# A change to a kernel

A Trainium2 kernel in raw Bass. Each change is traced through the code before it is run; then its result is given, and at the end why.

## The inputs

From the reference program:

~~~python
kernel_name = 'mk_vit_tower_cls_d1_tok_img768_r4_08d37b'
~~~

The reference program's inputs, by name, type and shape:

~~~text
x: float32 [16, 3, 96, 96]
cls_tok: float32 [1, 1, 192]
L0_tok_W: float32 [192, 768]
L0_tok_b: float32 [192]
L0_tok_ln_w: float32 [192]
L0_tok_ln_b: float32 [192]
L0_attn_down_W: float32 [192, 96]
L0_attn_down_b: float32 [96]
L0_attn_up_W: float32 [96, 192]
L0_attn_up_b: float32 [192]
L0_attn_f_in_W: float32 [96, 384]
L0_attn_f_conv_w: float32 [192, 4]
L0_attn_f_conv_b: float32 [192]
L0_attn_f_xproj_W: float32 [192, 56]
L0_attn_f_dt_W: float32 [24, 192]
L0_attn_f_dt_b: float32 [192]
L0_attn_f_A_log: float32 [192, 16]
L0_attn_f_D: float32 [192]
L0_attn_f_out_W: float32 [192, 96]
L0_attn_f_ln_g: float32 [96]
L0_attn_f_ln_b: float32 [96]
L0_attn_b_in_W: float32 [96, 384]
L0_attn_b_conv_w: float32 [192, 4]
L0_attn_b_conv_b: float32 [192]
L0_attn_b_xproj_W: float32 [192, 56]
L0_attn_b_dt_W: float32 [24, 192]
L0_attn_b_dt_b: float32 [192]
L0_attn_b_A_log: float32 [192, 16]
L0_attn_b_D: float32 [192]
L0_attn_b_out_W: float32 [192, 96]
L0_attn_b_ln_g: float32 [96]
L0_attn_b_ln_b: float32 [96]
L0_ffn_Wg: float32 [192, 8]
L0_ffn_W1: float32 [8, 192, 1024]
L0_ffn_W2: float32 [8, 512, 192]
~~~

## The kernel

This version passes the check below. Parts that the changes do not touch are left out, as marked.

~~~python
from contextlib import ExitStack
import numpy as np
import concourse.bass as bass
from concourse import mybir
ALU = mybir.AluOpType
ACT = mybir.ActivationFunctionType
AX = mybir.AxisListType
F32 = mybir.dt.float32
BF16 = mybir.dt.bfloat16
F16 = mybir.dt.float16
U32 = mybir.dt.uint32
P = 128
IMAGES, PATCH, SIDE = 16, 16, 6
SEQ = SIDE * SIDE + 1
N = IMAGES * SEQ
HALF = N // 2
TILES = -(-N // P)
NP_ = TILES * P
D = 192
DK = D // 2
PIX = 3 * PATCH * PATCH
PK = PIX // P
BN = 96
DI = 192
CH = 2 * DI
CC = CH // P
NS, TAPS, R = 16, 4, 24
E, TOP, H = 8, 2, 512
CAP = int(1.2 * N / E)
HC = H // P
KSLOTS = E * CAP
SLOTS = TOP * KSLOTS
EPS = 1e-5
SPLIT = 1024.0
QUADS = NS // 4
SEL = CC * NS
DT_BANK = (2, 0, 4)
DROP = 4096.0
C_W, C_B, C_DTB, C_D, C_A = 0, TAPS, TAPS + 1, TAPS + 2, TAPS + 3
CPAR = C_A + NS
R_TB, R_LW, R_UB, R_G = 0, D, 2 * D, 3 * D
RPAR = R_G + 2 * BN
W_DOWN, W_XS, W_Z, W_UP, W_G = 0, 2 * BN, 2 * BN + CH, 2 * BN + 2 * CH, 2 * BN + 2 * CH + D
W96 = W_G + 2 * E
K_PATCH, K_REV, K_CMP, K_BASE, K_TOK = np.cumsum([0, TILES, E, TILES * E, TILES]).tolist()
KCON = K_TOK + TILES
EXT = 3
XB, XC, XDT = 0, 2 * NS, 4 * NS
XROWS = XDT + 2 * R
def vit_mamba_moe(nc, a):
    with ExitStack() as ctx:
        def sb(name, shape, dt=F32):
            return ctx.enter_context(nc.sbuf_tensor(name, shape, dt))
        def sem(name):
            return ctx.enter_context(nc.semaphore(name))
# ... lines 56 to 58 left out
        rowp = sb("rowp", [P, RPAR])
# ... lines 60 to 65 left out
        outw = sb("outw", [P, CC, BN])
# ... lines 67 to 73 left out
        stats = sb("stats", [P, TILES, 2, 6])
        mv = sb("mv", [P, TILES, 2, 2])
        veps = sb("veps", [P, TILES, 2])
        halfpow = sb("halfpow", [P, TILES, 2])
        rst = sb("rst", [P, TILES, 2])
        h0 = sb("h0", [P, TILES, D])
# ... lines 80 to 106 left out
        yn = zn
# ... lines 108 to 140 left out
        ps = ctx.enter_context(nc.psum_tensor("ps", [P, 8, 512], F32))
        def halves(b):
            return ps[:, b:b + 2, 0:HALF]
        def split(ap):
            return ap.rearrange("p (s c) -> p s c", s=2)
        def img(ap, lo, hi):
            return ap.rearrange("p (i t) -> p i t", t=SEQ)[:, :, lo:hi]
# ... lines 148 to 158 left out
        s_v = sem("vector_chain")
        s_a = sem("scalar_chain")
        s_idle = sem("idle_operand_ready")
        s_var = sem("variance_ready")
# ... lines 163 to 188 left out
        s_lg = sem("log_done")
        s_relu = sem("relu_done")
        s_dt = sem("dt_ready")
        s_midc = sem("middle_part_of_C")
        s_loc = sem("low_part_of_C")
        s_du = sem("du_ready")
        s_aexp = sem("A_exponential")
        s_nA = sem("negA_ready")
        s_zero = sem("borders_zeroed")
        s_uD = sem("uD_ready")
        s_ysb = sem("y_copied")
        s_B = [sem(f"B_in_psum{i}") for i in range(2)]
        s_C = [sem(f"C_in_psum{i}") for i in range(2)]
        s_Bs = [sem(f"B_copied{i}") for i in range(2)]
        s_dA = [sem(f"dA_ready{i}") for i in range(2)]
        s_dbu = [sem(f"dBu_ready{i}") for i in range(4)]
        s_scan = [sem(f"scan_done{i}") for i in range(2)]
        s_hc = [sem(f"hC_ready{i}") for i in range(2)]
        s_acc = [sem(f"hC_summed{i}") for i in range(2)]
        s_gate = sem("y_gated")
        s_gr = sem("y_reversed")
        s_o = sem("mixer_out_in_psum")
        s_yc = sem("backward_centred")
        s_yb = sem("backward_scaled")
        s_yn = sem("mixer_normed")
        s_yt = sem("y_transposed")
        s_ytc = sem("yT_ready")
        s_up = sem("up_in_psum")
        s_x2 = sem("ffn_input_ready")
        s_xt = sem("ffn_input_transposed")
        s_xtc = sem("ffn_input_T_ready")
        s_lgp = sem("logits_in_psum")
        s_m = sem("score_gap_ready")
        s_em = sem("score_exp_ready")
        s_oh = sem("onehot_ready")
        s_pos = sem("positions_in_psum")
        s_disp = sem("dispatch_tiles")
        s_xh = sem("xhi_ready")
        s_xrr = sem("xrest_ready")
        s_xl = sem("xlo_ready")
        s_g = sem("gathered_in_psum")
        s_gc = [sem(f"gathered_copied{k}") for k in range(2)]
        s_w1 = [sem(f"up_weights{i}") for i in range(2)]
        s_w2 = [sem(f"down_weights{i}") for i in range(2)]
        s_hp = [sem(f"hidden_in_psum{i}") for i in range(2)]
# ... lines 234 to 249 left out
        def _(sp):
# ... lines 251 to 255 left out
            sp.dma_start(sel[:], a["sel"]).then_inc(s_sel, 16)
            sp.dma_start(outw[:], a["outw"]).then_inc(s_late, 16)
            sp.dma_start(tri[:], a["tri"]).then_inc(s_route, 16)
            sp.dma_start(ones[:], a["ones"]).then_inc(s_route, 16)
# ... lines 260 to 265 left out
            sp.dma_start(a["out"][N:, :].rearrange("(k c) d -> c k d", k=TOP), zrow[:].rearrange("c (k d) -> c k d", k=TOP)).then_inc(s_fill, 16)
            sp.wait_ge(s_var, 5)
            for t in range(TILES):
                rows = min(P, N - t * P)
                sp.dma_start(a["out"][t * P:t * P + rows, :], h0[0:rows, t, :]).then_inc(s_fill, 16)
            def load_up(e, slot, done):
                sp.wait_ge(s_hp[1], done)
                sp.dma_start(w1s[slot][:], a["W1"][bass.ds(e, 1)].rearrange("o p k h -> (o p) k h")).then_inc(s_w1[slot], 16)
            def load_down(e, slot, uses):
                sp.wait_ge(s_yec[slot], (uses + 1) * TOP)
                sp.dma_start(w2s[slot][:], a["W2"][bass.ds(e, 1)].rearrange("o p k h -> (o p) k h")).then_inc(s_w2[slot], 16)
# ... lines 277 to 285 left out
        def _(pool):
# ... lines 287 to 290 left out
            nc.gpsimd.memset(xlo[:, :, D:D + 1], 0.0).then_inc(s_ext, 1)
            def rstd(n, d=0):
                pool.wait_ge(s_var, n)
                nc.gpsimd.tensor_scalar(veps[:, :, d], mv[:, :, d, 1], EPS, None, ALU.add).then_inc(s_ve, 1)
                pool.wait_ge(s_ve, n)
                nc.gpsimd.tensor_tensor(rst[:, :, d], veps[:, :, d], halfpow[:, :, d], ALU.pow).then_inc(s_rs, 1)
            nc.gpsimd.memset(halfpow[:], -0.5).then_inc(s_hp5, 1)
            pool.wait_ge(s_hp5, 1)
            rstd(1)
            rstd(2)
            for c in range(CC):
                pool.wait_ge(s_u, c + 1)
                nc.gpsimd.tensor_scalar(uD[:, c, :], u[:, c, :], chanp[:, c, C_D:C_D + 1], None, ALU.mult).then_inc(s_uD, 1)
            pool.wait_ge(s_uD, CC)
            pool.wait_ge(s_midc, 1)
            nc.gpsimd.tensor_tensor(cparts[4 * NS:6 * NS, :], bcr[XC:XDT, :], cparts[2 * NS:4 * NS, :], ALU.subtract).then_inc(s_loc, 1)
            pool.wait_ge(s_loc, 1)
            def pool_quad(c, q):
                for i in range(4):
                    pool.wait_ge(s_Bs[i % 2], q * 2 + (c * 8 + i // 2 + 1))
                    nc.gpsimd.tensor_tensor(dBu[i], du[:, c, :], Bs[i % 2][:], ALU.mult).then_inc(s_dbu[i], 1)
            for i in range(4):
                pool.sem_inc(s_dbu[i], 1)
            for c in range(CC):
                pool.wait_ge(s_du, c + 1)
                if c == 0:
                    with pool.Fori(0, QUADS) as q:
                        pool_quad(c, q)
                    pool.wait_ge(s_lg, CC)
                    nc.gpsimd.memset(gR[:, :, N:], 0.0).then_inc(s_zero, 1)
                else:
                    with pool.Fori(0, QUADS - 1) as q:
                        pool_quad(c, q)
                    if c == 1:
                        pool.wait_ge(s_sz, CC)
                        pool.wait_ge(s_ysb, 1)
                        nc.gpsimd.tensor_tensor(g[:, 0, 0:N], ysb, sz[:, 0, :], ALU.mult).then_inc(s_gate, 1)
                    pool_quad(c, QUADS - 1)
            pool.wait_ge(s_ysb, 2)
            nc.gpsimd.tensor_tensor(g[:, 1, 0:N], ysb, sz[:, 1, :], ALU.mult).then_inc(s_gate, 1)
            nc.gpsimd.tensor_tensor(gR[:, 0, 0:N][:, ::-1], ysb, sz[:, 1, :], ALU.mult).then_inc(s_gate, 1)
            rstd(3, 1)
            rstd(4, 0)
            rstd(5)
            for i in range(2):
                pool.sem_inc(s_yfree[i], 1)
            pool.wait_ge(s_ic, 1)
            number = info[:].rearrange("c (b x) -> c b x", x=EXT)[:, :, 0]
            nc.gpsimd.tensor_scalar(empty[:], number, 0.0, None, ALU.is_equal).then_inc(s_dest, 1)
            nc.gpsimd.tensor_scalar(dest[:], number, SPLIT, -1.0, ALU.mult, ALU.add).then_inc(s_dest, 1)
            pool.wait_ge(s_dump, 16)
            pool.wait_ge(s_dest, 2)
            nc.gpsimd.tensor_tensor(empty[:], empty[:], dump[:], ALU.mult).then_inc(s_dest, 1)
            pool.wait_ge(s_dest, 3)
            nc.gpsimd.tensor_tensor(dest[:], dest[:], empty[:], ALU.add).then_inc(s_dest, 1)
            pool.wait_ge(s_dest, 4)
            nc.gpsimd.tensor_copy(destu[:], dest[:]).then_inc(s_dest, 1)
            pool.wait_ge(s_dest, 5)
            pool.wait_ge(s_fill, 16 * (TILES + 1))
            for e in range(E):
                if e > 0:
                    pool.wait_ge(s_yst[(e - 1) % 2], 16 * TOP * ((e - 1) // 2 + 1))
                    pool.sem_inc(s_yfree[(e - 1) % 2], 1)
                for k in range(TOP):
# ... lines 355 to 361 left out
        def _(act):
            chain = [0]
            def link(ins):
                chain[0] += 1
                ins.then_inc(s_a, 1)
                act.wait_ge(s_a, chain[0])
            for k in range(PK):
                act.dma_start(tokW[:, k, :], a["tokW"][:, k, :]).then_inc(s_px[k], 16)
            act.dma_start(rowp[:], a["rowp"].broadcast_to([P, RPAR])).then_inc(s_par, 16)
            act.dma_start(kcon[:], a["kcon"]).then_inc(s_par, 16)
            act.dma_start(w96[:], a["w96"]).then_inc(s_w96, 16)
# ... lines 373 to 376 left out
            act.wait_ge(s_zt, 3)
            nc.scalar.activation(znT[:, 512:1024], ps[0:DK, 6, :], ACT.Copy).then_inc(s_ztc, 1)
            nc.scalar.activation(znT[:, 1024:1280], ps[0:DK, 7, 0:256], ACT.Copy).then_inc(s_ztc, 1)
            act.wait_ge(s_hf, 1)
            nc.scalar.activation(hR[:], hF[:, ::-1], ACT.Copy).then_inc(s_hr, 1)
            act.wait_ge(s_hw, 1)
            for c in range(CC):
                act.wait_ge(s_xs, c + 1)
                link(nc.scalar.activation(split(xs[:, c, :]), halves(2 * c + 2), ACT.Copy))
                nc.scalar.activation(xc[:, c, :], xs[:, c, :], ACT.Identity, bias=halfw[:, c, TAPS:TAPS + 1],
                                     scale=halfw[:, c, TAPS - 1:TAPS]).then_inc(s_xc0, 1)
            for c in range(CC):
                act.wait_ge(s_xc, c + 1)
                nc.scalar.activation(th[:, c, :], xc[:, c, :], ACT.Tanh).then_inc(s_th, 1)
                act.wait_ge(s_zp, c + 1)
                nc.scalar.activation(split(sz[:, c, :]), halves(2 * c), ACT.Tanh, scale=0.5)
                nc.scalar.activation(split(zs[:, c, :]), halves(2 * c), ACT.Copy).then_inc(s_zth, 1)
            act.preload_act_table_set("natural_log_exp_and_others")
            nc.scalar.activation(negA[:].rearrange("p (c n) -> p c n", c=CC), chanp[:, :, C_A:C_A + NS], ACT.Exp).then_inc(s_aexp, 1)
            act.wait_ge(s_xp, 1)
            nc.scalar.activation(split(xdt[XDT:XROWS, :]), ps[XDT:XROWS, 6:8, 0:HALF], ACT.Copy).then_inc(s_xdt, 1)
            nc.scalar.activation(split(bparts[2 * NS:4 * NS, :]), ps[XB:XC, 6:8, 0:HALF], ACT.Copy).then_inc(s_hi, 1)
            nc.scalar.activation(split(cparts[0:2 * NS, :]), ps[XC:XDT, 6:8, 0:HALF], ACT.Copy).then_inc(s_hi, 1)
            def log1p_exp(c):
                act.wait_ge(s_ab, c + 1)
                link(nc.scalar.activation(ex[:, c, :], ab[:, c, :], ACT.Exp, scale=-1.0))
                nc.scalar.activation(lg[:, c, :], ex[:, c, :], ACT.Ln, bias=1.0).then_inc(s_lg, 1)
            for c in range(CC):
                act.wait_ge(s_dtp, c + 1)
                nc.scalar.activation(split(ab[:, c, :]), halves(DT_BANK[c]), ACT.Abs, bias=chanp[:, c, C_DTB:C_DTB + 1]).then_inc(s_ab, 1)
                if c == 0:
                    act.wait_ge(s_r1, 1)
                    nc.scalar.activation(bparts[0:2 * NS, :], bcr[XB:XC, :], ACT.Copy).then_inc(s_mid, 1)
                    log1p_exp(0)
            for c in range(1, CC):
# ... lines 412 to 414 left out
            def copy_b(slot, uses):
                act.wait_ge(s_B[slot], uses)
                nc.scalar.activation(split(Bs[slot][:]), halves(2), ACT.Copy).then_inc(s_Bs[slot], 1)
            def act_quad(c, q, copies, mid=None):
                for pair in range(2):
                    for i in range(2):
                        act.wait_ge(s_scan[i], q * 2 + (c * 8 + pair + 1))
                        nc.scalar.activation(img(dA[i][:], 1, SEQ), img(dt[:, c, :], 1, SEQ), ACT.Exp,
                                             scale=negA[:, bass.ds(q * 4 + (c * NS + 2 * pair + i), 1)]).then_inc(s_dA[i], 1)
                        if 2 * pair + i < copies:
                            act.wait_ge(s_dbu[2 * pair + i], q + (c * QUADS + 2))
                            copy_b(i, q * 2 + (c * 8 + pair + 2))
                    if pair == 0 and mid:
                        mid()
            def copy_y(c):
                for i in range(2):
                    act.wait_ge(s_acc[i], 8 * (c + 1) + 1)
                if c > 0:
                    act.wait_ge(s_gate, c)
                nc.scalar.activation(split(ysb), halves(0), ACT.Copy, scale=0.5).then_inc(s_ysb, 1)
            copy_b(0, 1)
            copy_b(1, 1)
            for c in range(CC):
                act.wait_ge(s_dt, c + 1)
                if c > 0:
                    act_quad(c, 0, 4, lambda: copy_y(c - 1))
                with act.Fori(min(c, 1), QUADS - (c == CC - 1)) as q:
                    act_quad(c, q, 4)
            act_quad(CC - 1, QUADS - 1, 2)
            act.preload_act_table_set("exp_and_others")
            act.wait_ge(s_rs, 3)
            act.wait_ge(s_yc, 1)
            for t in range(TILES):
                nc.scalar.activation(yn[:, t, BN:2 * BN], yn[:, t, BN:2 * BN], ACT.Copy, scale=rst[:, t, 1:2]).then_inc(s_yb, 1)
            act.wait_ge(s_yt, 4)
            nc.scalar.activation(yT[:, 0:512], ps[0:BN, 6, :], ACT.Identity, bias=bsum[:, 0:1]).then_inc(s_ytc, 1)
            act.wait_ge(s_yt, TILES)
            nc.scalar.activation(yT[:, 512:640], ps[0:BN, 7, 0:128], ACT.Identity, bias=bsum[:, 0:1]).then_inc(s_ytc, 1)
            act.wait_ge(s_xt, 3)
            nc.scalar.activation(xfT[:, 512:1024], ps[0:DK, 6, :], ACT.Copy).then_inc(s_xtc, 1)
            nc.scalar.activation(xfT[:, 1024:1280], ps[0:DK, 7, 0:256], ACT.Copy).then_inc(s_xtc, 1)
            nc.scalar.activation(xhi[:, :, 0:D], zn[:], ACT.Copy, scale=SPLIT).then_inc(s_xh, 1)
            act.wait_ge(s_m, 1)
            nc.scalar.activation(em[:], dm[:], ACT.Exp).then_inc(s_em, 1)
            act.wait_ge(s_xrr, 1)
            nc.scalar.activation(xlo[:, :, 0:D], xr[:], ACT.Copy).then_inc(s_xl, 1)
            for q in range(4):
                act.wait_ge(s_g, 2 * q + 1)
                cols = slice(q * SLOTS // 4, (q + 1) * SLOTS // 4)
                nc.scalar.activation(xgT[0:DK, 0, cols], ps[0:DK, 4 + 2 * (q % 2), 0:SLOTS // 4], ACT.Copy,
                                     scale=1.0 / SPLIT).then_inc(s_gc[0], 1)
            for i in range(2):
                act.sem_inc(s_yec[i], TOP)
            def gate_tanh(j, i):
                for s in range(2):
                    act.wait_ge(s_hp[s], j * 2 + (i + 1))
                    act.wait_ge(s_hg[s], j * 2 + (i + 1))
                    nc.scalar.activation(thg[s][:], ps[:, 2 * s:2 * s + 2, 2 * CAP:4 * CAP], ACT.Tanh,
                                         scale=0.5).then_inc(s_ht[s], 1)
            def copy_out(j, i):
                act.wait_ge(s_yfree[i], j + 1)
                for k in range(TOP):
                    act.wait_ge(s_ye[i], j * TOP + (TOP + k + 1))
                    nc.scalar.activation(ye[i][:, k, :], ps[0:CAP, 4 + 2 * k + i, 0:D], ACT.Copy,
                                         scale=info[:, bass.ds(j * (2 * EXT) + ((k * E + i) * EXT + 1 + k), 1)]).then_inc(s_yec[i], 1)
            gate_tanh(0, 0)
            act.wait_ge(s_info, 1)
            nc.scalar.activation(info[:], ps[0:CAP, 6, 0:TOP * E * EXT], ACT.Copy).then_inc(s_ic, 1)
            act.wait_ge(s_ic, 1)
            with act.Fori(0, E // 2 - 1) as j:
                gate_tanh(j, 1)
                copy_out(j, 0)
                gate_tanh(j + 1, 0)
                copy_out(j, 1)
            gate_tanh(E // 2 - 1, 1)
            copy_out(E // 2 - 1, 0)
            copy_out(E // 2 - 1, 1)
        @block.vector
        def _(dve):
            chain = [0]
            V = nc.vector
            V.memset(idle[:], 0.0).then_inc(s_idle, 1)
            def link(ins):
                chain[0] += 1
                ins.then_inc(s_v, 1)
                dve.wait_ge(s_v, chain[0])
            def step(ins):
                chain[0] += 1
                ins.then_inc(s_v, 1)
                return chain[0]
            def settle():
                dve.wait_ge(s_v, chain[0])
            def moments(cols, src, ready):
                for t in range(TILES):
                    ready(t)
                    for d in range(cols):
                        step(V.bn_stats(stats[:, t, d, :], src(t, d)))
                settle()
                for d in reversed(range(cols)):
                    for t in range(TILES):
                        last = V.bn_aggr(mv[:, t, d, :], stats[:, t, d, :])
                    last.then_inc(s_var, 1)
            dve.wait_ge(s_par, 48)
            done = []
            for t in range(TILES):
                dve.wait_ge(s_y, t + 1)
                done.append(step(V.scalar_tensor_tensor(h0[:, t, :], rowp[:, R_TB:R_TB + D], kcon[:, K_PATCH + t:K_PATCH + t + 1],
                                                        ps[:, t, 0:D], ALU.mult, ALU.add)))
            moments(1, lambda t, d: h0[:, t, :], lambda t: dve.wait_ge(s_v, done[t]))
            dve.wait_ge(s_var, 1)
            for t in range(TILES):
                step(V.scalar_tensor_tensor(h0[:, t, :], h0[:, t, :], mv[:, t, 0, 0:1], rowp[:, R_LW:R_LW + D], ALU.subtract, ALU.mult))
            settle()
            dve.wait_ge(s_rs, 1)
            done = [step(V.scalar_tensor_tensor(h0[:, t, :], h0[:, t, :], rst[:, t, 0:1], base[:, t, :], ALU.mult, ALU.add))
                    for t in range(TILES)]
            moments(1, lambda t, d: h0[:, t, :], lambda t: dve.wait_ge(s_v, done[t]))
            dve.wait_ge(s_var, 2)
            dve.wait_ge(s_rs, 2)
            for t in range(TILES):
                V.tensor_scalar(zn[:, t, :], h0[:, t, :], mv[:, t, 0, 0:1], rst[:, t, 0:1],
                                ALU.subtract, ALU.mult).then_inc(s_zn, 1)
            dve.wait_ge(s_zn, TILES)
            step(V.tensor_tensor(h0[:], h0[:], rowp[:, None, R_UB:R_UB + D].broadcast_to([P, TILES, D]), ALU.add))
            dve.wait_ge(s_zt, 1)
            V.tensor_copy(znT[:, 0:512], ps[0:DK, 5, :]).then_inc(s_ztc, 1)
            dve.wait_ge(s_chp, 16)
            V.tensor_scalar(halfw[:], chanp[:, :, 0:TAPS + 1], 0.5, None, ALU.mult).then_inc(s_hw, 1)
            dve.wait_ge(s_w96, 32)
            step(V.tensor_tensor(bsum[:], col96[:, 1:2], col96[:, 2:3], ALU.add))
            dve.wait_ge(s_h, 1)
            V.tensor_scalar(split(hF[:]), ps[0:BN, 0:2, 0:HALF], col96[:, 0:1], None, ALU.add).then_inc(s_hf, 1)
            dve.wait_ge(s_hw, 1)
            def silu_u(c):
                dve.wait_ge(s_th, c + 1)
                V.scalar_tensor_tensor(u[:, c, :], th[:, c, :], 1.0, xc[:, c, :], ALU.add, ALU.mult).then_inc(s_u, 1)
            done = [0] * CC
            for c, k in ((0, 1), (0, 2), (1, 1), (0, 3), (1, 2), (2, 1), (1, 3), (2, 2), (2, 3)):
                if k == 1:
                    dve.wait_ge(s_xc0, c + 1)
                else:
                    dve.wait_ge(s_v, done[c])
                o = img(xc[:, c, :], k, SEQ)
                ins = V.scalar_tensor_tensor(o, img(xs[:, c, :], 0, SEQ - k), halfw[:, c, TAPS - 1 - k:TAPS - k], o,
                                             ALU.mult, ALU.add)
                if k < TAPS - 1:
                    done[c] = step(ins)
                else:
                    ins.then_inc(s_xc, 1)
            for c in range(CC):
                silu_u(c)
# ... lines 566 to 568 left out
            dve.wait_ge(s_hi, 1)
            V.tensor_tensor(split(bcr[XB:XC, :]), ps[XB:XC, 6:8, 0:HALF], split(bparts[2 * NS:4 * NS, :]), ALU.subtract).then_inc(s_r1, 1)
            dve.wait_ge(s_hi, 2)
            V.tensor_tensor(split(bcr[XC:XDT, :]), ps[XC:XDT, 6:8, 0:HALF], split(cparts[0:2 * NS, :]), ALU.subtract).then_inc(s_r1, 1)
            dve.wait_ge(s_aexp, 1)
            V.tensor_scalar(negA[:], negA[:], -1.0, None, ALU.mult).then_inc(s_nA, 1)
            dve.wait_ge(s_r1, 2)
            V.tensor_copy(cparts[2 * NS:4 * NS, :], bcr[XC:XDT, :]).then_inc(s_midc, 1)
            def step_size(c):
                dve.wait_ge(s_relu, c + 1)
                dve.wait_ge(s_lg, c + 1)
                V.tensor_tensor(dt[:, c, :], dt[:, c, :], lg[:, c, :], ALU.add).then_inc(s_dt, 1)
                dve.wait_ge(s_dt, c + 1)
                V.tensor_tensor(du[:, c, :], dt[:, c, :], u[:, c, :], ALU.mult).then_inc(s_du, 1)
            for c in range(CC):
                dve.wait_ge(s_ab, c + 1)
                V.tensor_scalar(split(dt[:, c, :]), halves(DT_BANK[c]), chanp[:, c, C_DTB:C_DTB + 1], 0.0, ALU.add, ALU.max).then_inc(s_relu, 1)
                if c == 0:
                    dve.wait_ge(s_mid, 1)
                    V.tensor_tensor(bparts[4 * NS:6 * NS, :], bcr[XB:XC, :], bparts[0:2 * NS, :], ALU.subtract).then_inc(s_lo, 1)
                    step_size(0)
            for c in range(1, CC):
# ... lines 591 to 596 left out
                for pair in range(2):
                    uses = q * 2 + (c * 8 + pair)
                    for i in range(2):
                        dve.wait_ge(s_dA[i], uses + 1)
                        dve.wait_ge(s_dbu[2 * pair + i], q + (c * QUADS + 2))
                        dve.wait_ge(s_hc[i], uses + 1)
                        V.tensor_tensor_scan(hs[i][:], dA[i][:], dBu[2 * pair + i], 0.0, ALU.mult, ALU.add).then_inc(s_scan[i], 1)
                    for i in range(2):
                        dve.wait_ge(s_C[i], uses + 1)
                        dve.wait_ge(s_acc[i], uses + 1)
                        dve.wait_ge(s_scan[i], uses + 2)
                        V.tensor_tensor(split(hc[i][:]), split(hs[i][:]), halves(4 + 2 * i), ALU.mult).then_inc(s_hc[i], 1)
            for c in range(CC):
                with dve.Fori(0, QUADS) as q:
                    dve_quad(c, q)
            dve.wait_ge(s_sz, CC)
            dve.wait_ge(s_zero, 4)
            for i in range(2):
                dve.wait_ge(s_acc[i], 8 * CC + 1)
            V.scalar_tensor_tensor(split(gR[:, 1, 0:N][:, ::-1]), halves(0), 0.5, split(sz[:, 2, :]),
                                   ALU.mult, ALU.mult).then_inc(s_gr, 1)
            o_of = lambda t, d: ps[:, t // 2 * 2 + d, (t % 2) * BN:(t % 2 + 1) * BN]
            moments(2, o_of, lambda t: dve.wait_ge(s_o, min(t // 2 * 2 + 2, TILES)))
            dve.wait_ge(s_var, 4)
            for d in (1, 0):
                for t in range(TILES):
                    ins = V.scalar_tensor_tensor(yn[:, t, d * BN:(d + 1) * BN], o_of(t, d), mv[:, t, d, 0:1],
                                                 rowp[:, R_G + d * BN:R_G + (d + 1) * BN], ALU.subtract, ALU.mult)
                    if d == 0 or t < TILES - 1:
                        step(ins)
                    else:
                        ins.then_inc(s_yc, 1)
            settle()
            dve.wait_ge(s_rs, 4)
            for t in range(TILES):
                dve.wait_ge(s_yb, t + 1)
                V.scalar_tensor_tensor(yn[:, t, 0:BN], yn[:, t, 0:BN], rst[:, t, 0:1], yn[:, t, BN:2 * BN],
                                       ALU.mult, ALU.add).then_inc(s_yn, 1)
            done = []
            for t in range(TILES):
                dve.wait_ge(s_up, min(t // 2 * 2 + 2, TILES))
                done.append(step(V.tensor_tensor(h0[:, t, :], h0[:, t, :], ps[:, t // 2, (t % 2) * D:(t % 2 + 1) * D], ALU.add)))
            moments(1, lambda t, d: h0[:, t, :], lambda t: dve.wait_ge(s_v, done[t]))
            dve.wait_ge(s_var, 5)
            dve.wait_ge(s_rs, 5)
            for t in range(TILES):
                V.tensor_scalar(zn[:, t, :], h0[:, t, :], mv[:, t, 0, 0:1], rst[:, t, 0:1],
                                ALU.subtract, ALU.mult).then_inc(s_x2, 1)
            dve.wait_ge(s_xt, 1)
            V.tensor_copy(xfT[:, 0:512], ps[0:DK, 5, :]).then_inc(s_xtc, 1)
            dve.wait_ge(s_xh, 1)
            V.scalar_tensor_tensor(xr[:], zn[:], SPLIT, xhi[:, :, 0:D], ALU.mult, ALU.subtract).then_inc(s_xrr, 1)
            rev = kcon[:, None, K_REV:K_REV + E].broadcast_to([P, TILES, E])
            cmp = kcon[:, K_CMP:K_CMP + TILES * E].rearrange("p (t e) -> p t e", e=E)
            lgt = ps[:, 4, 0:TILES * E].rearrange("p (t e) -> p t e", e=E)
            dve.wait_ge(s_lgp, 1)
            for k in range(TOP):
                src = (lgt, lg2[:])[k]
                link(V.tensor_reduce(mx[:, k, :], src, AX.X, ALU.max))
                link(V.tensor_tensor(key[:], src, mx[:, k, :].rearrange("p (t o) -> p t o", o=1).broadcast_to([P, TILES, E]), ALU.is_equal))
                link(V.tensor_tensor(key[:], key[:], rev, ALU.mult))
                link(V.tensor_reduce(km[:, :, k], key[:], AX.X, ALU.max))
                ins = V.tensor_tensor(ohb[:, :, k, :], cmp, km[:, :, k:k + 1].broadcast_to([P, TILES, E]), ALU.is_equal)
                if k == 0:
                    link(ins)
                    link(V.scalar_tensor_tensor(lg2[:], ohb[:, :, 0, :], -3.0e38, lgt, ALU.mult, ALU.add))
                else:
                    ins.then_inc(s_oh, 1)
            V.tensor_tensor(dm[:], mx[:, 1, :], mx[:, 0, :], ALU.subtract).then_inc(s_m, 1)
            step(V.scalar_tensor_tensor(eb[:], km[:], -float(CAP),
                                        kcon[:, K_BASE:K_BASE + TILES].rearrange("p (t o) -> p t o", o=1).broadcast_to([P, TILES, TOP]),
                                        ALU.mult, ALU.add))
# ... lines 669 to 676 left out
            def dispatch(k):
                for t in range(TILES):
                    V.tensor_scalar(disp[:, t, k * KSLOTS:(k + 1) * KSLOTS], iota[:], slot[:, t, k:k + 1], None,
                                    ALU.is_equal).then_inc(s_disp, 1)
# ... lines 681 to 688 left out
            dve.wait_ge(s_ext, 3)
            V.scalar_tensor_tensor(xlo[:, :, D + 1:D + EXT], wtk, SPLIT, xhi[:, :, D + 1:D + EXT], ALU.mult, ALU.subtract).then_inc(s_ext, 1)
            dispatch(1)
            for q in range(4):
# ... lines 693 to 710 left out
        def _(pe):
            mm = nc.tensor.matmul
            def keep_warm(count, bank):
                with pe.Fori(0, max(count // 4, 1)):
                    for _ in range(min(count, 4)):
                        mm(ps[:, bank, :], idle[:, 0:P], idle[:], start=True, stop=True)
            pe.wait_ge(s_idle, 1)
            keep_warm(8, 7)
            for k in range(PK):
                pe.wait_ge(s_px[k], 32)
                for t in range(TILES):
                    last = mm(ps[:, t, 0:D], xT[:, k, t * P:(t + 1) * P], tokW[:, k, :], start=k == 0, stop=k == PK - 1)
                    if k == PK - 1:
                        last.then_inc(s_y, 1)
            def transpose_rows(ready, done):
                for q in range(2 * TILES):
                    k, t = divmod(q, TILES)
                    pe.wait_ge(ready, t + 1 if k == 0 else TILES)
                    last = nc.tensor.transpose(ps[0:DK, 5 + q // 4, (q % 4) * P:(q % 4 + 1) * P],
                                               zn[:, t, k * DK:(k + 1) * DK], ident[:])
                    if q % 4 == 3 or q == 2 * TILES - 1:
                        last.then_inc(done, 1)
            pe.wait_ge(s_id, 16)
            keep_warm(44, 7)
# ... lines 735 to 738 left out
            for h in range(2):
                for k in range(2):
                    last = mm(ps[0:BN, h, 0:HALF], w96[:, W_DOWN + k * BN:W_DOWN + (k + 1) * BN],
                              znT[:, k * NP_ + h * HALF:k * NP_ + (h + 1) * HALF], start=k == 0, stop=k == 1)
            last.then_inc(s_h, 1)
            parts = [[(0, P, hF)], [(0, 64, hF), (64, P, hR)], [(0, P, hR)]]
            def in_proj(col, bank, c, done):
                for lo, hi, src in parts[c]:
                    for h in range(2):
                        last = mm(ps[lo:hi, bank + h, 0:HALF], w96[:, col + c * P + lo:col + c * P + hi],
                                  src[:, h * HALF:(h + 1) * HALF], start=True, stop=True)
                last.then_inc(done, 1)
            keep_warm(2, 4)
            pe.wait_ge(s_hf, 1)
# ... lines 753 to 763 left out
            for c in range(CC):
                pe.wait_ge(s_u, c + 1)
                for h in range(2):
                    last = mm(ps[0:XROWS, 6 + h, 0:HALF], xpw[:, c, :], u[:, c, h * HALF:(h + 1) * HALF],
                              start=c == 0, stop=c == CC - 1)
            last.then_inc(s_xp, 1)
            pe.wait_ge(s_zth, 2)
            keep_warm(4, 2)
            pe.wait_ge(s_dtw, 16)
            pe.wait_ge(s_xdt, 1)
            for c in range(CC):
                pe.wait_ge(s_zth, max(DT_BANK[c] // 2, c - 1) + 1)
                for h in range(2):
                    last = mm(ps[:, DT_BANK[c] + h, 0:HALF], dtw[XDT:XROWS, c * P:(c + 1) * P],
                              xdt[XDT:XROWS, h * HALF:(h + 1) * HALF], start=True, stop=True)
                last.then_inc(s_dtp, 1)
            def bcast(bank, parts, idx, done):
                for h in range(2):
                    last = mm(ps[:, bank + h, 0:HALF], sel[:, idx, :].rearrange("p o m -> p (o m)"),
                              parts[:, h * HALF:(h + 1) * HALF], start=True, stop=True)
                last.then_inc(done, 1)
            pe.wait_ge(s_sel, 16)
            pe.wait_ge(s_lo, 1)
# ... lines 787 to 793 left out
            for k in range(1, 5):
                if k == 3:
                    keep_warm(4, 0)
                pe.wait_ge(s_Bs[(k - 1) % 2], (k - 1) // 2 + 1)
                bcast(2, bparts, slice(k, k + 1), s_B[k % 2])
                if k < 3:
                    bcast(2 + 2 * k, cparts, slice(k - 1, k), s_C[k - 1])
            pe.wait_ge(s_uD, CC)
            for i in range(2):
                pe.sem_inc(s_acc[i], 1)
            def pe_quad(c, q, more_b=4, more_c=4):
                for i in range(4):
                    pe.wait_ge(s_hc[i % 2], q * 2 + (c * 8 + i // 2 + 2))
                    for h in range(2):
                        last = mm(ps[:, h, 0:HALF], ident[:], hc[i % 2][:, h * HALF:(h + 1) * HALF],
                                  start=False, stop=False, skip_group_check=True)
                    last.then_inc(s_acc[i % 2], 1)
                    if i < more_c:
                        bcast(4 + 2 * (i % 2), cparts, bass.ds(q * 4 + (c * NS + i + 2), 1), s_C[i % 2])
                    if i < more_b:
                        pe.wait_ge(s_Bs[i % 2], q * 2 + (c * 8 + i // 2 + 3))
                        bcast(2, bparts, bass.ds(q * 4 + (c * NS + i + 5), 1), s_B[(i + 1) % 2])
            for c in range(CC):
                if c > 0:
                    pe.wait_ge(s_ysb, c)
                for h in range(2):
                    mm(ps[:, h, 0:HALF], ident[:], uD[:, c, h * HALF:(h + 1) * HALF],
                       start=True, stop=False, skip_group_check=True)
                with pe.Fori(0, QUADS - 2 * (c == CC - 1)) as q:
                    pe_quad(c, q)
            pe_quad(CC - 1, QUADS - 2, more_b=3)
            pe_quad(CC - 1, QUADS - 1, more_b=0, more_c=2)
            keep_warm(4, 2)
            pe.wait_ge(s_late, 16)
            pe.wait_ge(s_gate, 3)
            pe.wait_ge(s_zero, 4)
            pe.wait_ge(s_gr, 1)
            for t in range(TILES):
                rows = slice(t * P, (t + 1) * P)
                of, ob = (ps[:, t // 2 * 2 + d, (t % 2) * BN:(t % 2 + 1) * BN] for d in range(2))
                mm(of, g[:, 0, rows], outw[:, 0, :], start=True, stop=False)
                mm(of, g[0:64, 1, rows], outw[0:64, 1, :], start=False, stop=True)
                mm(ob, gR[:, 1, rows], outw[:, 2, :], start=True, stop=False)
                mm(ob, gR[64:P, 0, rows], outw[64:P, 1, :], start=False, stop=True).then_inc(s_o, 1)
            keep_warm(16, 6)
            for t in range(TILES):
                pe.wait_ge(s_yn, t + 1)
                nc.tensor.transpose(ps[0:BN, 6 + t // 4, (t % 4) * P:(t % 4 + 1) * P], yn[:, t, 0:BN],
                                    ident[:]).then_inc(s_yt, 1)
            keep_warm(4, 5)
            pe.wait_ge(s_ytc, 2)
            for t in range(TILES):
                mm(ps[:, t // 2, (t % 2) * D:(t % 2 + 1) * D], yT[:, t * P:(t + 1) * P], w96[:, W_UP:W_UP + D],
                   start=True, stop=True).then_inc(s_up, 1)
            keep_warm(24, 5)
            transpose_rows(s_x2, s_xt)
            keep_warm(4, 3)
            pe.wait_ge(s_xtc, 3)
            for t in range(TILES):
                for k in range(2):
                    last = mm(ps[:, 4, t * E:(t + 1) * E], xfT[:, k * NP_ + t * P:k * NP_ + (t + 1) * P],
                              w96[:, W_G + k * E:W_G + (k + 1) * E], start=k == 0, stop=k == 1)
            last.then_inc(s_lgp, 1)
            keep_warm(8, 3)
            pe.wait_ge(s_route, 48)
            pe.wait_ge(s_oh, 1)
            for t in range(TILES):
                for b in range(t + 1):
                    last = mm(ps[:, 5, t * TOP * E:(t + 1) * TOP * E], tri[:] if b == t else ones[:],
                              ohb[:, b].rearrange("p k e -> p (k e)"), start=b == 0, stop=b == t)
            last.then_inc(s_pos, 1)
            keep_warm(8, 3)
            pe.wait_ge(s_xl, 1)
            for q in range(4):
                for k in range(2):
# ... lines 869 to 874 left out
                    for t in range(TILES):
                        pe.wait_ge(s_disp, t + 1 if q < 2 else TILES + t + 1)
                        for part in (xhi, xlo):
                            last = mm(ps[0:width, 4 + 2 * (q % 2) + k, 0:SLOTS // 4], part[:, t, k * DK:k * DK + width],
                                      disp[:, t, q * SLOTS // 4:(q + 1) * SLOTS // 4], start=n == 0, stop=n == 2 * TILES - 1)
                            n += 1
                    last.then_inc(s_g, 1)
            for k in range(2):
                pe.wait_ge(s_gc[k], 3)
            for i in range(2):
                pe.sem_inc(s_ye[i], TOP)
            def up(j, i):
                pe.wait_ge(s_w1[i], j * 16 + 16)
                for s in range(2):
                    pe.wait_ge(s_act[s], j * 2 + (i + 1))
                    for q in range(2 * s, 2 * s + 2):
                        for half in range(2):
                            for k in range(2):
                                src = xgT[0:DK, k, :].rearrange("p (k e c) -> p e k c", k=TOP, e=E)[:, bass.ds(j * 2 + i, 1)]
                                col = half * H + q * P
                                last = mm(ps[:, q, half * 2 * CAP:(half + 1) * 2 * CAP].rearrange("p (k c) -> p k c", k=TOP),
                                          w1s[i][:, k, col:col + P], src.rearrange("p o k c -> p (o k) c"),
                                          start=k == 0, stop=k == 1)
                    last.then_inc(s_hp[s], 1)
            def down(j, i):
                pe.wait_ge(s_w2[i], j * 16 + 16)
                pe.wait_ge(s_yec[i], (j + 1) * TOP)
                if i == 0:
                    pe.wait_ge(s_ic, 1)
                for s in range(2):
                    pe.wait_ge(s_act[s], j * 2 + (i + 2))
                for k in range(TOP):
                    for q in range(HC):
                        last = mm(ps[0:CAP, 4 + 2 * k + i, 0:D], act_t[i][:, q, k * CAP:(k + 1) * CAP],
                                  w2s[i][:, q, :], start=q == 0, stop=q == HC - 1)
                    last.then_inc(s_ye[i], 1)
            up(0, 0)
            for k in range(2):
                pe.wait_ge(s_gc[k], 4)
            for b in range(TOP * E):
                last = nc.tensor.transpose(ps[0:CAP, 6, b * EXT:(b + 1) * EXT], xgT[DK:DK + EXT, 1, b * CAP:(b + 1) * CAP],
                                           ident[DK:DK + EXT, DK:DK + EXT])
            last.then_inc(s_info, 1)
            with pe.Fori(0, E // 2 - 1) as j:
                up(j, 1)
# ... lines 920 to 925 left out
def kernel(**inputs):
# ... lines 927 to 929 left out
    I = {k: np.asarray(v) for k, v in inputs.items()}
    f32 = np.float32
    def both(name):
        v = np.concatenate([I["L0_attn_f_" + name], I["L0_attn_b_" + name]], axis=0)
        return v.reshape((CC, P) + v.shape[1:]).swapaxes(0, 1)
# ... lines 935 to 942 left out
    rowp = np.concatenate([I["L0_tok_b"], I["L0_tok_ln_w"], I["L0_attn_up_b"], I["L0_attn_f_ln_g"],
                           I["L0_attn_b_ln_g"]])[None]
    col96 = np.stack([I["L0_attn_down_b"], I["L0_attn_f_ln_b"], I["L0_attn_b_ln_b"]], axis=1)
    def rows96(w):
        return w.reshape(2, DK, -1).transpose(1, 0, 2).reshape(DK, -1)
# ... lines 948 to 965 left out
    rev = np.tile(E - np.arange(E), (P, 1))
# ... lines 967 to 969 left out
    arrays = {
# ... lines 971 to 980 left out
        "iota": np.tile(np.arange(KSLOTS), (P, 1)).astype(np.float16),
# ... lines 982 to 987 left out
    aps = {k: nc.dram_tensor(k + "_dram", v.shape, mybir.dt.from_np(v.dtype), kind="ExternalInput").ap()
           for k, v in arrays.items()}
    aps["out"] = nc.dram_tensor("out_dram", (N + TOP * CAP, D), F32, kind="ExternalOutput").ap()
# ... lines 991 to 994 left out
~~~

## The check

Each version is built for the chip and then run in the instruction-level simulator with its race detector on. The run must end, and the outputs must be finite and agree with the reference within bounds. A version can fail by a data race, a semaphore race, a deadlock, NaN or inf, wrong values, a read of memory that it has not written, or a refusal by the build. The simulator fills memory that was never written with NaN and refuses most reads of bytes that still belong to an earlier tile.

## Change 1, to the kernel above

~~~diff
--- before.py
+++ after.py
@@ -207,9 +207,10 @@
         s_acc = [sem(f"hC_summed{i}") for i in range(2)]
         s_gate = sem("y_gated")
         s_gr = sem("y_reversed")
-        s_o = sem("mixer_out_in_psum")
-        s_yc = sem("backward_centred")
-        s_yb = sem("backward_scaled")
+        s_o = sem("backward_out_in_psum")
+        s_of = sem("forward_out_in_psum")
+        s_yc = sem("directions_centred")
+        s_yf = sem("forward_scaled")
         s_yn = sem("mixer_normed")
         s_yt = sem("y_transposed")
         s_ytc = sem("yT_ready")
@@ -329,8 +330,8 @@
             pool.wait_ge(s_ysb, 2)
             nc.gpsimd.tensor_tensor(g[:, 1, 0:N], ysb, sz[:, 1, :], ALU.mult).then_inc(s_gate, 1)
             nc.gpsimd.tensor_tensor(gR[:, 0, 0:N][:, ::-1], ysb, sz[:, 1, :], ALU.mult).then_inc(s_gate, 1)
-            rstd(3, 1)
-            rstd(4, 0)
+            rstd(3, 0)
+            rstd(4, 1)
             rstd(5)
             for i in range(2):
                 pool.sem_inc(s_yfree[i], 1)
@@ -445,7 +446,7 @@
             act.wait_ge(s_rs, 3)
             act.wait_ge(s_yc, 1)
             for t in range(TILES):
-                nc.scalar.activation(yn[:, t, BN:2 * BN], yn[:, t, BN:2 * BN], ACT.Copy, scale=rst[:, t, 1:2]).then_inc(s_yb, 1)
+                nc.scalar.activation(yn[:, t, 0:BN], yn[:, t, 0:BN], ACT.Copy, scale=rst[:, t, 0:1]).then_inc(s_yf, 1)
             act.wait_ge(s_yt, 4)
             nc.scalar.activation(yT[:, 0:512], ps[0:BN, 6, :], ACT.Identity, bias=bsum[:, 0:1]).then_inc(s_ytc, 1)
             act.wait_ge(s_yt, TILES)
@@ -504,23 +505,21 @@
                 return chain[0]
             def settle():
                 dve.wait_ge(s_v, chain[0])
-            def moments(cols, src, ready):
+            def moments(src, ready, d=0):
                 for t in range(TILES):
                     ready(t)
-                    for d in range(cols):
-                        step(V.bn_stats(stats[:, t, d, :], src(t, d)))
+                    step(V.bn_stats(stats[:, t, d, :], src(t)))
                 settle()
-                for d in reversed(range(cols)):
-                    for t in range(TILES):
-                        last = V.bn_aggr(mv[:, t, d, :], stats[:, t, d, :])
-                    last.then_inc(s_var, 1)
+                for t in range(TILES):
+                    last = V.bn_aggr(mv[:, t, d, :], stats[:, t, d, :])
+                last.then_inc(s_var, 1)
             dve.wait_ge(s_par, 48)
             done = []
             for t in range(TILES):
                 dve.wait_ge(s_y, t + 1)
                 done.append(step(V.scalar_tensor_tensor(h0[:, t, :], rowp[:, R_TB:R_TB + D], kcon[:, K_PATCH + t:K_PATCH + t + 1],
                                                         ps[:, t, 0:D], ALU.mult, ALU.add)))
-            moments(1, lambda t, d: h0[:, t, :], lambda t: dve.wait_ge(s_v, done[t]))
+            moments(lambda t: h0[:, t, :], lambda t: dve.wait_ge(s_v, done[t]))
             dve.wait_ge(s_var, 1)
             for t in range(TILES):
                 step(V.scalar_tensor_tensor(h0[:, t, :], h0[:, t, :], mv[:, t, 0, 0:1], rowp[:, R_LW:R_LW + D], ALU.subtract, ALU.mult))
@@ -528,7 +527,7 @@
             dve.wait_ge(s_rs, 1)
             done = [step(V.scalar_tensor_tensor(h0[:, t, :], h0[:, t, :], rst[:, t, 0:1], base[:, t, :], ALU.mult, ALU.add))
                     for t in range(TILES)]
-            moments(1, lambda t, d: h0[:, t, :], lambda t: dve.wait_ge(s_v, done[t]))
+            moments(lambda t: h0[:, t, :], lambda t: dve.wait_ge(s_v, done[t]))
             dve.wait_ge(s_var, 2)
             dve.wait_ge(s_rs, 2)
             for t in range(TILES):
@@ -615,28 +614,30 @@
                 dve.wait_ge(s_acc[i], 8 * CC + 1)
             V.scalar_tensor_tensor(split(gR[:, 1, 0:N][:, ::-1]), halves(0), 0.5, split(sz[:, 2, :]),
                                    ALU.mult, ALU.mult).then_inc(s_gr, 1)
-            o_of = lambda t, d: ps[:, t // 2 * 2 + d, (t % 2) * BN:(t % 2 + 1) * BN]
-            moments(2, o_of, lambda t: dve.wait_ge(s_o, min(t // 2 * 2 + 2, TILES)))
+            def centre(d, src):
+                for t in range(TILES):
+                    last = V.scalar_tensor_tensor(yn[:, t, d * BN:(d + 1) * BN], src(t), mv[:, t, d, 0:1],
+                                                  rowp[:, R_G + d * BN:R_G + (d + 1) * BN], ALU.subtract, ALU.mult)
+                last.then_inc(s_yc, 1)
+            of = lambda t: ps[:, 2, t * BN:(t + 1) * BN]
+            moments(of, lambda t: dve.wait_ge(s_of, 1), 0)
+            dve.wait_ge(s_var, 3)
+            centre(0, of)
+            ob = lambda t: ps[:, 4 + t // 2, (t % 2) * BN:(t % 2 + 1) * BN]
+            moments(ob, lambda t: dve.wait_ge(s_o, min(t // 2 * 2 + 2, TILES)), 1)
             dve.wait_ge(s_var, 4)
-            for d in (1, 0):
-                for t in range(TILES):
-                    ins = V.scalar_tensor_tensor(yn[:, t, d * BN:(d + 1) * BN], o_of(t, d), mv[:, t, d, 0:1],
-                                                 rowp[:, R_G + d * BN:R_G + (d + 1) * BN], ALU.subtract, ALU.mult)
-                    if d == 0 or t < TILES - 1:
-                        step(ins)
-                    else:
-                        ins.then_inc(s_yc, 1)
-            settle()
+            centre(1, ob)
+            dve.wait_ge(s_yc, 2)
             dve.wait_ge(s_rs, 4)
             for t in range(TILES):
-                dve.wait_ge(s_yb, t + 1)
-                V.scalar_tensor_tensor(yn[:, t, 0:BN], yn[:, t, 0:BN], rst[:, t, 0:1], yn[:, t, BN:2 * BN],
+                dve.wait_ge(s_yf, t + 1)
+                V.scalar_tensor_tensor(yn[:, t, 0:BN], yn[:, t, BN:2 * BN], rst[:, t, 1:2], yn[:, t, 0:BN],
                                        ALU.mult, ALU.add).then_inc(s_yn, 1)
             done = []
             for t in range(TILES):
                 dve.wait_ge(s_up, min(t // 2 * 2 + 2, TILES))
                 done.append(step(V.tensor_tensor(h0[:, t, :], h0[:, t, :], ps[:, t // 2, (t % 2) * D:(t % 2 + 1) * D], ALU.add)))
-            moments(1, lambda t, d: h0[:, t, :], lambda t: dve.wait_ge(s_v, done[t]))
+            moments(lambda t: h0[:, t, :], lambda t: dve.wait_ge(s_v, done[t]))
             dve.wait_ge(s_var, 5)
             dve.wait_ge(s_rs, 5)
             for t in range(TILES):
@@ -823,16 +824,19 @@
                     pe_quad(c, q)
             pe_quad(CC - 1, QUADS - 2, more_b=3)
             pe_quad(CC - 1, QUADS - 1, more_b=0, more_c=2)
-            keep_warm(4, 2)
             pe.wait_ge(s_late, 16)
             pe.wait_ge(s_gate, 3)
             pe.wait_ge(s_zero, 4)
+            for t in range(TILES):
+                rows = slice(t * P, (t + 1) * P)
+                of = ps[:, 2, t * BN:(t + 1) * BN]
+                mm(of, g[:, 0, rows], outw[:, 0, :], start=True, stop=False)
+                last = mm(of, g[0:64, 1, rows], outw[0:64, 1, :], start=False, stop=True)
+            last.then_inc(s_of, 1)
             pe.wait_ge(s_gr, 1)
             for t in range(TILES):
                 rows = slice(t * P, (t + 1) * P)
-                of, ob = (ps[:, t // 2 * 2 + d, (t % 2) * BN:(t % 2 + 1) * BN] for d in range(2))
-                mm(of, g[:, 0, rows], outw[:, 0, :], start=True, stop=False)
-                mm(of, g[0:64, 1, rows], outw[0:64, 1, :], start=False, stop=True)
+                ob = ps[:, 4 + t // 2, (t % 2) * BN:(t % 2 + 1) * BN]
                 mm(ob, gR[:, 1, rows], outw[:, 2, :], start=True, stop=False)
                 mm(ob, gR[64:P, 0, rows], outw[64:P, 1, :], start=False, stop=True).then_inc(s_o, 1)
             keep_warm(16, 6)
~~~

### Trace

1. Hunks in order.
 - Semaphores: `s_o` keeps its place under a new string, `s_of` is new, `s_yb` becomes `s_yf`.
 - Pool: `rstd(3, 0)` and `rstd(4, 1)` swap directions, touching `veps`, `mv`, `rst` columns 0 and 1.
 - Scalar: the scaling loop moves from `yn[:, t, BN:2 * BN]` with `rst[..., 1:2]` to `yn[:, t, 0:BN]` with `rst[..., 0:1]`, counted on `s_yf`.
 - Vector: `moments` takes one direction `d`, with three call sites rewritten. The mixer norm becomes moments, centre(0), moments, centre(1), then a combine with swapped roles. It reads PSUM bank 2 (forward) and banks 4 and up (backward).
 - Tensor: `keep_warm(4, 2)` is removed. Forward products go to bank 2 with one `s_of`, before the `s_gr` wait. Backward products go to `4 + t // 2`. `keep_warm(16, 6)` after them stays.

2. Shapes. SEQ = 37, N = 592, HALF = 296, TILES = 5, BN = 96. Forward slices are `ps[:, 2, t * BN:(t + 1) * BN]`: t = 0 gives 0:96, t = 2 gives 192:288, t = 4 gives 384:480. All fit the 512 fp32 of one bank. Backward slices: t = 0, 1 in bank 4, t = 2, 3 in bank 5, t = 4 in bank 6 columns 0:96.

3. Is bank 2 free when the forward products start? Its last users are `bcast(2, bparts, ...)` on the tensor engine and the scalar `copy_b`, which reads `halves(2)`. The last `pe_quad` waits on `s_hc`. The vector product behind that follows a scan that waited `s_dbu[2 * pair + i]`, and the pool increments that after waiting `s_Bs`. So the last copies out of banks 2 and 3 are complete before the last `s_hc` waits pass. The removed `keep_warm(4, 2)` carried no wait, so no ordering left with it.

4. Are the forward operands ready? `g` chunks 0 and 1 come from the pool under `s_gate`, and `pe.wait_ge(s_gate, 3)` stands before the loop. The border zeros are under `s_zero`, waited to 4, and `outw` is under `s_late`. Some of the zeroing lines are left out, but the wait on them did not move later than the reads. Meanwhile the vector engine may be reading banks 0 and 1 for `gR[:, 1, ...]`; bank 2 is separate, so no collision there.

5. Accumulation in bank 2: each tile is a start=True, stop=False pair followed by a start=False, stop=True product. Tile t + 1's start clears written bits across the bank, but tile t has already finished, and the Trainium skill's PSUM page states that only bits are cleared, not data. Closed. The vector engine waits `s_of` 1, set by the last product; matmuls complete in program order (TensorE page), so every forward tile has landed.

6. Counting `s_var`: 1 and 2 from the first two norms, 3 from forward, 4 from backward, 5 from the last. The pool's `rstd(3, 0)` waits 3 and reads `mv[:, :, 0, 1]`, the forward variance; `rstd(4, 1)` waits 4 and reads direction 1. The scalar engine waits `s_rs` 3 and `s_yc` 1, the latter set by the last tile of centre(0), and then reads `rst[:, t, 0:1]`. These match.

7. Could the scalar in-place scaling of `yn[:, t, 0:BN]` meet centre(1)? That writes `yn[:, t, BN:2 * BN]`: different bytes. The combine waits `s_yc` 2, `s_rs` 4 and `s_yf` t + 1, then reads backward times `rst[..., 1:2]` plus forward. Mathematically this is the old sum with roles exchanged. `rstd(5)` rewrites `rst` direction 0 only after `s_var` 5, which lies behind every `s_yf` wait.

8. Are banks 4 to 6 free for the backward products? C broadcasts used `halves(4)` and `halves(6)`, banks 4 to 7. Their vector readers precede the `gR` write that raises `s_gr`, and the tensor engine waits `s_gr` 1. In order.

9. After the backward products, who touches their banks next? The loop's last trip, t = 4, does
 `ob = ps[:, 4 + t // 2, (t % 2) * BN:(t % 2 + 1) * BN]`, that is `ps[:, 6, 0:96]`, and raises `s_o` to 5. The next tensor statement is `keep_warm(16, 6)`: Fori over 4 trips of 4 matmuls, each
 `mm(ps[:, bank, :], idle[:, 0:P], idle[:], start=True, stop=True)` with bank = 6. Each one writes all 512 columns of bank 6 on 128 partitions.

10. Does anything hold that warm-up until the vector engine has read tile 4? Vector side: `moments(ob, lambda t: dve.wait_ge(s_o, min(t // 2 * 2 + 2, TILES)), 1)` gives thresholds 2, 2, 4, 4, 5. So `bn_stats` of tile 4 reads bank 6 after `s_o` reaches 5, and `centre(1, ob)` reads it again after `s_var` 4. Tensor side: between the last `then_inc(s_o, 1)` and the sixteen matmuls there is no wait at all; the next one is `pe.wait_ge(s_yn, t + 1)` after the warm-up. Nothing orders those writes against the two vector reads.

11. Was this safe before? The old placement was `t // 2 * 2 + d`, banks 0 to 5, so bank 6 was scratch for the warm-up. The new placement moves tile 4 into that scratch bank.

12. The consequence: the warm-up follows tile 4 on the in-order tensor queue, and `idle` was set by `V.memset(idle[:], 0.0)`, so zeros replace the backward output of tile 4. The vector engine starts tile 4 only after `s_o` 5, with earlier statistics queued in front, while the tensor engine streams on. The PSUM page says a TensorE write with a VectorE access in one bank and quadrant is a collision that hardware does not arbitrate. Even with lucky timing the read and the writes remain unordered.

13. Remaining places. The `yn` transposes into bank 6 wait `s_yn` 1, after all centre reads: ordered. The up products into banks 0 to 2 wait `s_ytc` 2, behind all transposes, hence behind the bank 2 reads. `keep_warm(4, 5)` comes after `s_yn` 5, so the backward reads of bank 5 are over. No wait on `s_yb` remains in the printed lines.

14. Weighing: semaphore counts, operands and roles agree, with no sign of a deadlock or a refused operand. The one fault is `keep_warm(16, 6)` over live tile 4 in bank 6, present on every schedule since no wait separates the pair. Wrong finite values would follow at the end, but the race detector should meet the unordered write and read first. The forecast is a data race on PSUM bank 6.

Verdict before the run: it fails with a data race (chance of passing: 3 in 100).

### Result

The version failed with a data race.

~~~text
PsumBankConflict: PSUM bank conflict (core 0): DVE READ(ps) and the earlier PE WRITE(ps) both use PSUM bank 6, partitions 0-31, and nothing orders them: the earlier instruction is PE instruction #490 and engine DVE is only synchronized with PE instructions through #474.
Prior Instruction I-1928 :  PE Matmult out=[dt.float32@ps_set+3072:[[4096, 128], [1, 512]]] in=[dt.bfloat16@idle_set:[[512, 128], [1, 512]], dt.bfloat16@idle_set:[[512, 128], [1, 128]]] start_tensor_calc=True stop_tensor_calc=True tile_size=(128, 128) tile_position=(0, 0) 
Current Instruction I-1137 : DVE BNStats wait:S[backward_out_in_psum]>=5 out=[dt.float32@stats_set+54:[[60, 128], [1, 6]]] in=[dt.float32@ps_set+3072:[[4096, 128], [1, 96]]]  update:S[vector_chain]++1
~~~

## Trying a fix

Steps 9 to 12 found it. Offset 3072 is 6 * 512, bank 6; stats offset 54 is 4 * 12 + 6, tile 4, direction 1. PE #474 is the last backward product; #490 is the sixteenth matmul of `keep_warm(16, 6)`. The warm-up needs a bank without live data.

~~~diff
--- before.py
+++ after.py
@@ -840,5 +840,5 @@
                 mm(ob, gR[:, 1, rows], outw[:, 2, :], start=True, stop=False)
                 mm(ob, gR[64:P, 0, rows], outw[64:P, 1, :], start=False, stop=True).then_inc(s_o, 1)
-            keep_warm(16, 6)
+            keep_warm(16, 7)
             for t in range(TILES):
                 pe.wait_ge(s_yn, t + 1)
~~~

Forward results occupy bank 2, backward results banks 4 to 6, so bank 7 holds nothing live. Its last vector reads precede the `gR` write behind `s_gr`, which the tensor engine has awaited. The tile 4 transpose into bank 7 follows in queue order, and the scalar read waits for `s_yt`. No count or space changes. The remaining risk is a second fault in the reordered norm, hidden so far; the counts of `s_var`, `s_rs`, `s_yc` and `s_yf` agree. Chance of passing: 93 in 100.

The patched version passed the check.

The run confirms that bank 7 is free for the warm-up and that backward tile 4 can stay in bank 6; it was not run on a chip. The patch cures the fault: the sixteen matmuls no longer write a bank that the vector engine still has to read. It adds no wait and gives up no overlap and no part of the change. No other place needs mending in the printed lines.

## Why change 1 failed

The deciding rule, in the message and the Trainium skill's PSUM page, is that two engines on one bank and quadrant must be ordered. Before the change the placement `t // 2 * 2 + d` used banks 0 to 5, so the warm-up bank held nothing live. A chip could be harmed too: the page gives `PSUM_COLLISION` where the two accesses overlap in time, and by the code zeros overwrite tile 4, with nothing to hold them until it is read (not run).

The trace in hindsight. The forecast was right, by the true cause. Steps 9 and 10 decided it, and step 11 named what had protected the old placement.

The result settles the pair of instructions and the order in which the checker meets them: the warm-up write first, then BNStats of tile 4. The patched version bears out steps 3 to 8 and 13 in the simulator, on semaphore counts, swapped roles, bank 2 and the backward products in banks 4 to 6. Step 4 rested partly on zeroing lines left out, and said so. No second fault was named, and the passing run shows none behind the first.

To carry over. When matmul outputs move to other PSUM banks, compute the bank of every trip, the last one included, and compare these banks with every warm-up or scratch write that follows on the tensor queue without a wait on the reader.
